# Projection bias put into PSUM by a TensorE row-selecting matmul instead of ScalarE seed copies

A Trainium2 kernel in raw Bass, reviewed for correctness before it was run.

## The reference

~~~python
import numpy as np
import jax
import jax.numpy as jnp
def _softmax(x, axis=-1):
    return jax.nn.softmax(x, axis=axis)
def _gelu(x):
    return jax.nn.gelu(x, approximate=True)
def _silu(x):
    return jax.nn.silu(x)
def _sigmoid(x):
    return jax.nn.sigmoid(x)
def _layernorm(x, axis=-1, eps=1e-05):
    m = jnp.mean(x, axis=axis, keepdims=True)
    v = jnp.var(x, axis=axis, keepdims=True)
    return (x - m) / jnp.sqrt(v + eps)
def _scatter_add(tgt, idx, src, axis=0):
    return tgt.at[idx].add(src)
def _segment_sum(src, seg, n):
    return jax.ops.segment_sum(src, seg, n)
kernel_name = 'mk_adj_resnorm_d1_adj_r2_c05e53'
def setup_inputs(seed: int=0):
    np.random.seed(seed)
    _w = jnp.asarray
    def _rec_inputs():
        import jax
        import jax.numpy as jnp
        _gk = jax.random.key(seed)
        x = -0.0004039 + 1 * jax.random.normal(jax.random.fold_in(_gk, 1), (32, 256, 384), jnp.float32)
        _a = jax.random.bernoulli(jax.random.fold_in(_gk, 2), 0.03125, (32, 256, 256))
        _af = _a.astype(jnp.float32)
        adj = _af
        return (x, adj)
    x, adj = _rec_inputs()
    def _L0_gnn_setup():
        import jax, jax.numpy as jnp
        import numpy as np
        B, L, H = (8, 1024, 384)
        LN_EPS = 1e-12
        key = jax.random.key(seed)
        ks = jax.random.split(key, 10)
        hidden_state = jax.random.normal(ks[0], (B, L, H), dtype=jnp.float32)
        adjacency = jax.random.randint(ks[1], (B, L, L), 0, 2).astype(jnp.float32)
        bound = 1.0 / np.sqrt(H)
        W_left = jax.random.normal(ks[2], (H, H), dtype=jnp.float32) * np.sqrt(2.0 / (H + H))
        b_left = jax.random.uniform(ks[3], (H,), minval=-bound, maxval=bound, dtype=jnp.float32)
        W_self = jax.random.normal(ks[4], (H, H), dtype=jnp.float32) * np.sqrt(2.0 / (H + H))
        b_self = jax.random.uniform(ks[5], (H,), minval=-bound, maxval=bound, dtype=jnp.float32)
        W_right = jax.random.normal(ks[6], (H, H), dtype=jnp.float32) * np.sqrt(2.0 / (H + H))
        b_right = jax.random.uniform(ks[7], (H,), minval=-bound, maxval=bound, dtype=jnp.float32)
        gamma = jnp.ones((H,), dtype=jnp.float32)
        beta = jnp.zeros((H,), dtype=jnp.float32)
        return {'hidden_state': hidden_state, 'adjacency': adjacency, 'W_left': W_left, 'b_left': b_left, 'W_self': W_self, 'b_self': b_self, 'W_right': W_right, 'b_right': b_right, 'gamma': gamma, 'beta': beta}
    _L0_gnn_all = _L0_gnn_setup()
    _L0_gnn_in = {k: v for k, v in _L0_gnn_all.items() if k in ('W_left', 'b_left', 'W_self', 'b_self', 'W_right', 'b_right', 'gamma', 'beta')}
    del _L0_gnn_all
    return {'x': x, 'adj': adj, 'L0_gnn_W_left': _L0_gnn_in['W_left'], 'L0_gnn_b_left': _L0_gnn_in['b_left'], 'L0_gnn_W_self': _L0_gnn_in['W_self'], 'L0_gnn_b_self': _L0_gnn_in['b_self'], 'L0_gnn_W_right': _L0_gnn_in['W_right'], 'L0_gnn_b_right': _L0_gnn_in['b_right'], 'L0_gnn_gamma': _L0_gnn_in['gamma'], 'L0_gnn_beta': _L0_gnn_in['beta']}
def reference(x, adj, L0_gnn_W_left, L0_gnn_b_left, L0_gnn_W_self, L0_gnn_b_self, L0_gnn_W_right, L0_gnn_b_right, L0_gnn_gamma, L0_gnn_beta):
    import jax
    import jax.numpy as jnp
    def _L0_gnn_ref(hidden_state, adjacency, W_left, b_left, W_self, b_self, W_right, b_right, gamma, beta):
        import jax, jax.numpy as jnp
        import numpy as np
        B, L, H = (8, 1024, 384)
        LN_EPS = 1e-12
        h = hidden_state
        d = h.shape[-1]
        n = h.shape[1]
        u = jnp.einsum('bld,bmd->blm', h, h) / jnp.sqrt(jnp.asarray(d, h.dtype))
        p = jax.nn.softmax(u, axis=-1)
        delta = p * adjacency
        attn = delta / (jnp.sum(delta, axis=2, keepdims=True) + 1e-10)
        h_left = jnp.einsum('bld,ed->ble', h, W_left) + b_left
        h_self = jnp.einsum('bld,ed->ble', h, W_self) + b_self
        h_right = jnp.einsum('bld,ed->ble', h, W_right) + b_right
        i = jnp.arange(n)[:, None]
        j = jnp.arange(n)[None, :]
        attn_left = jnp.where(j > i, attn, 0.0)
        attn_right = jnp.where(j < i, attn, 0.0)
        diag_a = jnp.diagonal(attn, axis1=1, axis2=2)
        ctx = jnp.einsum('blm,bmd->bld', attn_left, h_left) + diag_a[..., None] * h_self + jnp.einsum('blm,bmd->bld', attn_right, h_right)
        mu = jnp.mean(ctx, axis=-1, keepdims=True)
        var = jnp.mean(jnp.square(ctx - mu), axis=-1, keepdims=True)
        o = (ctx - mu) / jnp.sqrt(var + LN_EPS) * gamma + beta
        return jax.nn.relu(o)
    x = _layernorm(x + _L0_gnn_ref(x, adj, L0_gnn_W_left, L0_gnn_b_left, L0_gnn_W_self, L0_gnn_b_self, L0_gnn_W_right, L0_gnn_b_right, L0_gnn_gamma, L0_gnn_beta), axis=-1)
    return x
_drawn_inputs = setup_inputs
def setup_inputs(seed=0):
    import zlib
    import numpy as np
    out = dict(_drawn_inputs(seed))
    spreads = {'L0_gnn_gamma': (1.0, 0.2), 'L0_gnn_beta': (0.0, 0.1)}
    factors = {'L0_gnn_b_self': 8.0}
    for name, (base, spread) in spreads.items():
        noise = np.random.default_rng([zlib.crc32(name.encode()), seed]).standard_normal(out[name].shape)
        drawn = base * np.exp(spread * noise) if base else spread * noise
        out[name] = jnp.asarray(drawn.astype(out[name].dtype))
    for name, factor in factors.items():
        out[name] = (out[name] * factor).astype(out[name].dtype)
    return out
~~~

## The kernel before

This version passed the check below.

~~~python
from contextlib import ExitStack
import concourse.bass as bass
from concourse import mybir
P = 128
UNROLL = 4
F32 = mybir.dt.float32
F32R = mybir.dt.float32r
ALU = mybir.AluOpType
ACT = mybir.ActivationFunctionType
AX = mybir.AxisListType.X
LN1_EPS = 1e-12
LN2_EPS = 1e-5
SUM_EPS = 1e-10
class Batch:
    def __init__(self, turn, u):
        self.turn, self.u = turn, u
        self.b = UNROLL * turn + u if isinstance(turn, int) else None
    def plus(self, d):
        return Batch(self.turn, self.u + d)
    def exists(self, batches):
        return self.b is None or 0 <= self.b < batches
    def n(self, per, c=0):
        return self.turn * (UNROLL * per) + (self.u * per + c)
    def slot(self, ring):
        return self.u % ring
    def loads(self, ring, c=0):
        return self.turn * (16 * UNROLL // ring) + 16 * (self.u // ring + c)
def every_batch(eng, batches, one):
    turns = batches // UNROLL
    for u in range(UNROLL):
        one(Batch(0, u))
    with eng.Fori(1, turns - 1) as turn:
        for u in range(UNROLL):
            one(Batch(turn, u))
    for u in range(UNROLL):
        one(Batch(turns - 1, u))
def gnn_resnorm(nc, x, x_t, adj, wt_left, b_left, wt_self, b_self, wt_right, b_right, gamma, beta, out):
    BATCHES, L, H = x.shape
    T = L // P
    C = H // P
    assert T == 2 and C == 3 and BATCHES % UNROLL == 0
    SCALE = 1.0 / float(H) ** 0.5
    LEFT, RIGHT, SELF = range(3)
    WARM_UP = 16
    GROUPS = [(LEFT, 0), (RIGHT, 0), (LEFT, 1), (RIGHT, 1), (SELF, 0), (SELF, 1)]
    NG, NSPLIT, PBANKS = 6, 4, 4
    BANK = 512
    ONE = H
    HE = H + 2
    BLOCKS = [(0, 0), (1, 1), (1, 0), (0, 1)]
    FULL, MASK_LEFT, MASK_RIGHT = range(3)
    ATTEND = [
        [(MASK_LEFT, 0, 0), (MASK_RIGHT, 0, 1), (FULL, 2, 2)],
        [(FULL, 3, 1), (MASK_LEFT, 1, 2), (MASK_RIGHT, 1, 3)],
    ]
    with ExitStack() as ctx:
        def sb(name, shape, dt=F32):
            return ctx.enter_context(nc.sbuf_tensor(name, shape, dt))
        def psum(name, shape):
            return ctx.enter_context(nc.psum_tensor(name, shape, F32))
        def sem(name):
            return ctx.enter_context(nc.semaphore(name))
        ident = sb("ident", [P, P])
        zeros = sb("zeros", [P, HE], F32R)
        minus_half = sb("minus_half", [P, 2 * T])
        w_raw = [sb(f"w_raw{w}", [P, C, H]) for w in range(3)]
        w_hi = [sb(f"w_hi{w}", [P, C, H], F32R) for w in range(3)]
        w_lo = [sb(f"w_lo{w}", [P, C, H], F32R) for w in range(3)]
        bias = [sb(f"bias{w}", [P, HE]) for w in range(3)]
        gamma_sb = sb("gamma_sb", [P, H])
        beta_sb = sb("beta_sb", [P, H])
        x_sb = [sb(f"x_sb{i}", [P, T, H]) for i in range(UNROLL)]
        xt_sb = [sb(f"xt_sb{i}", [P, C, L]) for i in range(UNROLL)]
        adj_sb = [sb(f"adj_sb{i}", [P, T, L]) for i in range(UNROLL)]
        xt_hi = [sb(f"xt_hi{i}", [P, C, L], F32R) for i in range(2)]
        xt_lo = [sb(f"xt_lo{i}", [P, C, L], F32R) for i in range(2)]
        z_sum = [sb(f"z_sum{i}", [P, T]) for i in range(2)]
        diag = [sb(f"diag{i}", [P, T]) for i in range(2)]
        y_sb = [sb(f"y_sb{i}", [P, T, H]) for i in range(2)]
        out_sb = [sb(f"out_sb{i}", [P, T, H]) for i in range(2)]
        row_max = sb("row_max", [P, T])
        neg_max = sb("neg_max", [P, T])
        delta = sb("delta", [P, T, L])
        on_diag = sb("on_diag", [P, T, P])
        dt_full = sb("dt_full", [P, 2, T * T, P], F32R)
        dt_left = sb("dt_left", [P, 2, T, P], F32R)
        dt_right = sb("dt_right", [P, 2, T, P], F32R)
        proj_hi = sb("proj_hi", [P, NSPLIT, HE], F32R)
        proj_lo = sb("proj_lo", [P, NSPLIT, HE], F32R)
        stats1 = sb("stats1", [P, T, 6])
        stats2 = sb("stats2", [P, T, 6])
        moments = sb("moments", [P, 2 * T, 2])
        denom = sb("denom", [P, T])
        eps = sb("eps", [P, 2 * T])
        var_eps = sb("var_eps", [P, 2 * T])
        rstd = sb("rstd", [P, 2 * T])
        shift = sb("shift", [P, 2 * T])
        normed = sb("normed", [P, T, H])
        scaled = sb("scaled", [P, T, H])
        shifted = sb("shifted", [P, T, H])
        ps_scores = psum("ps_scores", [P, T, L])
        ps_dt = psum("ps_dt", [P, T * T, P])
        ps_proj = [psum(f"ps_proj{i}", [P, BANK]) for i in range(PBANKS)]
        ps_ctx = psum("ps_ctx", [P, T, BANK])
        x_loaded = [sem(f"x_loaded{i}") for i in range(UNROLL)]
        xt_loaded = [sem(f"xt_loaded{i}") for i in range(UNROLL)]
        adj_loaded = [sem(f"adj_loaded{i}") for i in range(UNROLL)]
        w_loaded = [sem(f"w_loaded{w}") for w in range(3)]
        biases_loaded = sem("biases_loaded")
        vectors_loaded = sem("vectors_loaded")
        stored = [sem(f"stored{i}") for i in range(2)]
        ident_zeroed = sem("ident_zeroed")
        ident_ready = sem("ident_ready")
        minus_half_ready = sem("minus_half_ready")
        zeros_ready = sem("zeros_ready")
        ones_ready = sem("ones_ready")
        moments_ready = sem("moments_ready")
        w_hi_ready = sem("w_hi_ready")
        w_lo_ready = [sem(f"w_lo_ready{w}") for w in range(3)]
        banks_opened = sem("banks_opened")
        scores_ready = sem("scores_ready")
        dt_ready = sem("dt_ready")
        proj_ready = sem("proj_ready")
        ctx_ready = sem("ctx_ready")
        xt_hi_ready = sem("xt_hi_ready")
        neg_max_ready = sem("neg_max_ready")
        exp_ready = sem("exp_ready")
        dt_hi_ready = sem("dt_hi_ready")
        proj_hi_ready = sem("proj_hi_ready")
        proj_seeded = sem("proj_seeded")
        ctx_seeded = sem("ctx_seeded")
        normed_ready = sem("normed_ready")
        out_ready = sem("out_ready")
        xt_lo_ready = sem("xt_lo_ready")
        row_max_ready = sem("row_max_ready")
        delta_ready = sem("delta_ready")
        diag_ready = sem("diag_ready")
        dt_lo_ready = sem("dt_lo_ready")
        proj_lo_ready = sem("proj_lo_ready")
        stats1_ready = sem("stats1_ready")
        moments1_ready = sem("moments1_ready")
        denom_ready = sem("denom_ready")
        eps_ready = sem("eps_ready")
        var_eps_ready = sem("var_eps_ready")
        shift_ready = sem("shift_ready")
        y_ready = sem("y_ready")
        stats2_ready = sem("stats2_ready")
        moments2_ready = sem("moments2_ready")
        triangles_ready = sem("triangles_ready")
        rstd_ready = sem("rstd_ready")
        scaled_ready = [sem(f"scaled_ready{t}") for t in range(T)]
        shifted_ready = [sem(f"shifted_ready{t}") for t in range(T)]
        x_rows = x.rearrange("b (t p) h -> b p t h", p=P)
        xt_rows = x_t.rearrange("b (c p) l -> b p c l", p=P)
        adj_rows = adj.rearrange("b (t p) m -> b p t m", p=P)
        out_rows = out.rearrange("b (t p) h -> b p t h", p=P)
        def bank(at, g):
            assert UNROLL * NG % PBANKS == 0
            return (at.u * NG + g) % PBANKS
        block = ctx.enter_context(nc.Block())
        @block.sync
        def _(sp):
            def load(b, slot):
                sp.dma_start(xt_sb[slot][:], xt_rows[b]).then_inc(xt_loaded[slot], 16)
                sp.dma_start(x_sb[slot][:], x_rows[b]).then_inc(x_loaded[slot], 16)
                sp.dma_start(adj_sb[slot][:], adj_rows[b]).then_inc(adj_loaded[slot], 16)
            sp.dma_start(xt_sb[0][:], xt_rows[0]).then_inc(xt_loaded[0], 16)
            biases = (b_left, b_right, b_self)
            for w, wt in ((LEFT, wt_left), (RIGHT, wt_right), (SELF, wt_self)):
                sp.dma_start(w_raw[w][:], wt.rearrange("(c p) e -> p c e", p=P)).then_inc(w_loaded[w], 16)
                if w == LEFT:
                    for v in range(3):
                        sp.dma_start(bias[v][:, 0:H], biases[v].partition_broadcast(P)).then_inc(biases_loaded, 16)
                    sp.dma_start(adj_sb[0][:], adj_rows[0]).then_inc(adj_loaded[0], 16)
            for to, vector in ((gamma_sb, gamma), (beta_sb, beta)):
                sp.dma_start(to[:], vector.partition_broadcast(P)).then_inc(vectors_loaded, 16)
            sp.dma_start(x_sb[0][:], x_rows[0]).then_inc(x_loaded[0], 16)
            for b in range(1, UNROLL):
                load(b, b)
            def store(at):
                sp.wait_ge(out_ready, at.n(T, T))
                sp.dma_start(out_rows[at.n(1)], out_sb[at.slot(2)][:]).then_inc(stored[at.slot(2)], 16)
            def one(at):
                ahead, behind = at.plus(2), at.plus(-2)
                if behind.exists(BATCHES):
                    if ahead.exists(BATCHES):
                        sp.wait_ge(y_ready, behind.n(T, T))
                        load(ahead.n(1), ahead.slot(UNROLL))
                    store(behind)
            every_batch(sp, BATCHES, one)
            end = Batch(BATCHES // UNROLL, 0)
            store(end.plus(-2))
            store(end.plus(-1))
            for s in stored:
                sp.wait_ge(s, 16 * (BATCHES // 2))
        @block.tensor
        def _(pe):
            def product(to, pairs, seeded):
                passes = [(s[i], m[j]) for s, m in pairs for i, j in ((0, 0), (0, 1), (1, 0))]
                for k, (stationary, moving) in enumerate(passes):
                    mm = nc.tensor.matmul(to, stationary, moving, start=(k == 0 and not seeded),
                                          stop=(k == len(passes) - 1), skip_group_check=seeded)
                return mm
            def xt(at, c, a, b):
                par = at.slot(2)
                return xt_hi[par][:, c, a:b], xt_lo[par][:, c, a:b]
            def scores(at):
                pe.wait_ge(xt_lo_ready, at.n(1, 1))
                if at.b != 0:
                    pe.wait_ge(delta_ready, at.n(1, 0))
                for t in range(T):
                    mm = product(ps_scores[:, t, :], [(xt(at, c, t * P, (t + 1) * P), xt(at, c, 0, L)) for c in range(C)], False)
                mm.then_inc(scores_ready, 1)
            def project(at, g):
                w, t = GROUPS[g]
                if at.b == 0 and t == 0:
                    pe.wait_ge(w_lo_ready[w], 1)
                pe.wait_ge(proj_seeded, at.n(NG, g + 1))
                product(ps_proj[bank(at, g)][:, 0:H],
                        [(xt(at, c, t * P, (t + 1) * P), (w_hi[w][:, c, :], w_lo[w][:, c, :])) for c in range(C)],
                        True).then_inc(proj_ready, 1)
            def turn_delta(at):
                pe.wait_ge(delta_ready, at.n(1, 1))
                if at.b != 0:
                    pe.wait_ge(dt_lo_ready, at.n(1, 0))
                for i, (m, t) in enumerate(BLOCKS):
                    mm = nc.tensor.transpose(ps_dt[:, i, :], delta[:, t, m * P:(m + 1) * P], ident[:])
                mm.then_inc(dt_ready, 1)
            def attend(at, t):
                if t == 0:
                    pe.wait_ge(triangles_ready, at.n(2, 2))
                pe.wait_ge(ctx_seeded, at.n(T, t + 1))
                from_ = (dt_full, dt_left, dt_right)
                for which, blk, g in ATTEND[t]:
                    pe.wait_ge(proj_lo_ready, at.n(NSPLIT, g + 1))
                    hi, lo = (from_[which][:, half, blk, :] for half in range(2))
                    m_hi, m_lo = proj_hi[:, g, :], proj_lo[:, g, :]
                    for s, m in ((hi, m_hi), (hi, m_lo), (lo, m_hi)):
                        mm = nc.tensor.matmul(ps_ctx[:, t, 0:HE], s, m, start=False, stop=True, skip_group_check=True)
                mm.then_inc(ctx_ready, 1)
            pe.wait_ge(zeros_ready, 1)
            for to in (*(p[:, 0:HE] for p in ps_proj), *(ps_ctx[:, t, 0:HE] for t in range(T))):
                mm = nc.tensor.matmul(to, zeros[:, 0:P], zeros[:], start=True, stop=True)
            mm.then_inc(banks_opened, 1)
            pe.wait_ge(ident_ready, 1)
            for _ in range(WARM_UP):
                nc.tensor.transpose(ps_dt[:, 0, :], ident[:], ident[:])
            first = Batch(0, 0)
            scores(first)
            def one(at):
                nxt = at.plus(1)
                project(at, 0)
                project(at, 1)
                turn_delta(at)
                project(at, 2)
                project(at, 3)
                project(at, 4)
                project(at, 5)
                if nxt.exists(BATCHES):
                    scores(nxt)
                for t in range(T):
                    attend(at, t)
            every_batch(pe, BATCHES, one)
        @block.scalar
        def _(act):
            def split_xt(at):
                act.wait_ge(xt_loaded[at.slot(UNROLL)], at.loads(UNROLL, 1))
                nc.scalar.activation(xt_hi[at.slot(2)][:], xt_sb[at.slot(UNROLL)][:], ACT.Copy).then_inc(xt_hi_ready, 1)
            def exps(at):
                act.wait_ge(row_max_ready, at.n(1, 1))
                nc.scalar.activation(neg_max[:], row_max[:], ACT.Copy, scale=-SCALE).then_inc(neg_max_ready, 1)
                act.wait_ge(neg_max_ready, at.n(1, 1))
                for t in range(T):
                    nc.scalar.activation(ps_scores[:, t, :], ps_scores[:, t, :], ACT.Exp, bias=neg_max[:, t:t + 1],
                                         scale=SCALE, accum_out=z_sum[at.slot(2)][:, t:t + 1]).then_inc(exp_ready, 1)
            def seed_proj(at, g):
                w, _ = GROUPS[g]
                if g >= PBANKS:
                    act.wait_ge(proj_lo_ready, at.n(NSPLIT, g - PBANKS + 1))
                elif at.b != 0 and g + 2 < NSPLIT:
                    act.wait_ge(proj_lo_ready, at.n(NSPLIT, g + 2 + 1 - NSPLIT))
                elif at.b != 0:
                    act.wait_ge(ctx_seeded, at.n(T, g + 2 + 1 - NSPLIT - T))
                to = HE if w == SELF else H
                nc.scalar.activation(ps_proj[bank(at, g)][:, 0:to], bias[w][:, 0:to], ACT.Copy).then_inc(proj_seeded, 1)
            def split_proj(at, g):
                act.wait_ge(proj_ready, at.n(NG, g + 1))
                nc.scalar.activation(proj_hi[:, g, 0:H], ps_proj[bank(at, g)][:, 0:H], ACT.Copy).then_inc(proj_hi_ready, 1)
            def split_delta(at):
                act.wait_ge(dt_ready, at.n(1, 1))
                nc.scalar.activation(dt_full[:, 0, :, :], ps_dt[:], ACT.Copy).then_inc(dt_hi_ready, 1)
            def seed_ctx(at, t):
                act.wait_ge(proj_ready, at.n(NG, NSPLIT + t + 1))
                if t == 0:
                    act.wait_ge(diag_ready, at.n(T, T))
                nc.scalar.activation(ps_ctx[:, t, 0:HE], ps_proj[bank(at, NSPLIT + t)][:, 0:HE], ACT.Copy,
                                     scale=diag[at.slot(2)][:, t:t + 1]).then_inc(ctx_seeded, 1)
            def normalise(at):
                act.wait_ge(shift_ready, at.n(1, 1))
                for t in range(T):
                    nc.scalar.activation(normed[:, t, :], ps_ctx[:, t, 0:H], ACT.Identity, bias=shift[:, t:t + 1],
                                         scale=rstd[:, t:t + 1]).then_inc(normed_ready, 1)
            def outputs(at):
                act.wait_ge(shift_ready, at.n(1, 2))
                if at.plus(-2).exists(BATCHES):
                    act.wait_ge(stored[at.slot(2)], at.loads(2, 0))
                for t in range(T):
                    nc.scalar.activation(out_sb[at.slot(2)][:, t, :], y_sb[at.slot(2)][:, t, :], ACT.Identity,
                                         bias=shift[:, T + t:T + t + 1], scale=rstd[:, T + t:T + t + 1]
                                         ).then_inc(out_ready, 1)
            first = Batch(0, 0)
            split_xt(first)
            act.wait_ge(banks_opened, 1)
            act.wait_ge(ones_ready, 1)
            act.wait_ge(w_loaded[LEFT], 16)
            nc.scalar.activation(w_hi[LEFT][:], w_raw[LEFT][:], ACT.Copy).then_inc(w_hi_ready, 1)
            act.wait_ge(biases_loaded, 3 * 16)
            for g in range(PBANKS):
                seed_proj(first, g)
            for w in (RIGHT, SELF):
                act.wait_ge(w_loaded[w], 16)
                nc.scalar.activation(w_hi[w][:], w_raw[w][:], ACT.Copy).then_inc(w_hi_ready, 1)
            exps(first)
            def one(at):
                nxt = at.plus(1)
                before, second = at.plus(-1), at.plus(-2)
                split_proj(at, 0)
                if before.exists(BATCHES):
                    normalise(before)
                split_proj(at, 1)
                split_delta(at)
                seed_proj(at, 4)
                seed_proj(at, 5)
                split_proj(at, 2)
                if nxt.exists(BATCHES):
                    split_xt(nxt)
                    seed_proj(nxt, 0)
                split_proj(at, 3)
                if second.exists(BATCHES):
                    outputs(second)
                seed_ctx(at, 0)
                if nxt.exists(BATCHES):
                    seed_proj(nxt, 1)
                    seed_proj(nxt, 2)
                seed_ctx(at, 1)
                if nxt.exists(BATCHES):
                    seed_proj(nxt, 3)
                    exps(nxt)
            every_batch(act, BATCHES, one)
            end = Batch(BATCHES // UNROLL, 0)
            normalise(end.plus(-1))
            outputs(end.plus(-2))
            outputs(end.plus(-1))
        @block.vector
        def _(dve):
            def split_xt(at):
                dve.wait_ge(xt_hi_ready, at.n(1, 1))
                nc.vector.tensor_tensor(xt_lo[at.slot(2)][:], xt_sb[at.slot(UNROLL)][:],
                                        xt_hi[at.slot(2)][:].bitcast(F32), ALU.subtract).then_inc(xt_lo_ready, 1)
            def maxima(at):
                dve.wait_ge(scores_ready, at.n(1, 1))
                nc.vector.reduce_max(row_max[:], ps_scores[:], AX).then_inc(row_max_ready, 1)
            def deltas(at):
                dve.wait_ge(adj_loaded[at.slot(UNROLL)], at.loads(UNROLL, 1))
                dve.wait_ge(exp_ready, at.n(T, T))
                nc.vector.tensor_tensor(delta[:], ps_scores[:], adj_sb[at.slot(UNROLL)][:], ALU.mult).then_inc(delta_ready, 1)
            def diagonal(at):
                dve.wait_ge(delta_ready, at.n(1, 1))
                for t in range(T):
                    nc.vector.scalar_tensor_tensor(on_diag[:, t, :], delta[:, t, t * P:(t + 1) * P], 1.0, ident[:],
                                                   ALU.mult, ALU.mult, accum_out=diag[at.slot(2)][:, t:t + 1]
                                                   ).then_inc(diag_ready, 1)
            def split_proj(at, g):
                dve.wait_ge(proj_hi_ready, at.n(NSPLIT, g + 1))
                nc.vector.tensor_tensor(proj_lo[:, g, 0:H], ps_proj[bank(at, g)][:, 0:H],
                                        proj_hi[:, g, 0:H].bitcast(F32), ALU.subtract).then_inc(proj_lo_ready, 1)
            def split_delta(at):
                dve.wait_ge(dt_hi_ready, at.n(1, 1))
                nc.vector.tensor_tensor(dt_full[:, 1, :, :], ps_dt[:], dt_full[:, 0, :, :].bitcast(F32),
                                        ALU.subtract).then_inc(dt_lo_ready, 1)
            def context_stats(at, t):
                dve.wait_ge(ctx_ready, at.n(T, t + 1))
                nc.vector.bn_stats(stats1[:, t, :], ps_ctx[:, t, 0:H]).then_inc(stats1_ready, 1)
            def norm_variances(at):
                dve.wait_ge(stats1_ready, at.n(T, T))
                nc.vector.scalar_tensor_tensor(denom[:], z_sum[at.slot(2)][:], SUM_EPS, ps_ctx[:, :, ONE], ALU.mult, ALU.add
                                               ).then_inc(denom_ready, 1)
                for t in range(T):
                    nc.vector.bn_aggr(moments[:, t, :], stats1[:, t, :]).then_inc(moments1_ready, 1)
                dve.wait_ge(denom_ready, at.n(1, 1))
                nc.vector.scalar_tensor_tensor(eps[:, 0:T], denom[:], LN1_EPS, denom[:], ALU.mult, ALU.mult
                                               ).then_inc(eps_ready, 1)
            def norm_var_eps(at, moments1, moments2):
                dve.wait_ge(moments1_ready, moments1)
                if moments2 is not None:
                    dve.wait_ge(moments2_ready, moments2)
                dve.wait_ge(eps_ready, moments1_eps(at))
                nc.vector.tensor_tensor(var_eps[:], moments[:, :, 1], eps[:], ALU.add).then_inc(var_eps_ready, 1)
            def moments1_eps(at):
                return at.n(1, 1)
            def norm_shift(at):
                dve.wait_ge(rstd_ready, at.n(1, 1))
                nc.vector.scalar_tensor_tensor(shift[:], moments[:, :, 0], -1.0, rstd[:], ALU.mult, ALU.mult
                                               ).then_inc(shift_ready, 1)
            def residual(at, t):
                dve.wait_ge(shifted_ready[t], at.n(1, 1))
                if t == 0:
                    dve.wait_ge(x_loaded[at.slot(UNROLL)], at.loads(UNROLL, 1))
                nc.vector.scalar_tensor_tensor(y_sb[at.slot(2)][:, t, :], shifted[:, t, :], 0.0, x_sb[at.slot(UNROLL)][:, t, :],
                                               ALU.max, ALU.add).then_inc(y_ready, 1)
            def residual_stats(at, t):
                dve.wait_ge(y_ready, at.n(T, t + 1))
                nc.vector.bn_stats(stats2[:, t, :], y_sb[at.slot(2)][:, t, :]).then_inc(stats2_ready, 1)
            def residual_moments(at):
                for t in range(T):
                    nc.vector.bn_aggr(moments[:, T + t, :], stats2[:, t, :]).then_inc(moments2_ready, 1)
            def split_weight(w):
                dve.wait_ge(w_hi_ready, w + 1)
                nc.vector.tensor_tensor(w_lo[w][:], w_raw[w][:], w_hi[w][:].bitcast(F32), ALU.subtract
                                        ).then_inc(w_lo_ready[w], 1)
            nc.vector.memset(zeros[:].bitcast(F32), 0.0).then_inc(zeros_ready, 1)
            nc.vector.memset(bias[SELF][:, ONE:ONE + 1], 1.0)
            nc.vector.memset(bias[SELF][:, ONE + 1:HE], 0.0).then_inc(ones_ready, 1)
            nc.vector.memset(proj_hi[:, :, ONE:ONE + 1].bitcast(F32), 1.0)
            nc.vector.memset(proj_hi[:, :, ONE + 1:HE].bitcast(F32), 0.0)
            nc.vector.memset(proj_lo[:, :, ONE:HE].bitcast(F32), 0.0)
            nc.vector.memset(eps[:], LN2_EPS)
            nc.vector.memset(moments[:], 1.0).then_inc(moments_ready, 1)
            first = Batch(0, 0)
            split_xt(first)
            split_weight(LEFT)
            split_weight(RIGHT)
            maxima(first)
            dve.wait_ge(moments_ready, 1)
            deltas(first)
            dve.wait_ge(ident_ready, 1)
            def one(at):
                before, second = at.plus(-1), at.plus(-2)
                nxt = at.plus(1)
                if before.exists(BATCHES):
                    context_stats(before, 1)
                    norm_variances(before)
                    norm_var_eps(before, before.n(T, T), second.n(T, T) if second.exists(BATCHES) else None)
                diagonal(at)
                if before.exists(BATCHES):
                    norm_shift(before)
                split_proj(at, 0)
                split_proj(at, 1)
                split_delta(at)
                if before.exists(BATCHES):
                    residual(before, 0)
                    residual_stats(before, 0)
                split_proj(at, 2)
                if nxt.exists(BATCHES):
                    split_xt(nxt)
                if before.exists(BATCHES):
                    residual(before, 1)
                    residual_stats(before, 1)
                    dve.wait_ge(stats2_ready, before.n(T, T))
                split_proj(at, 3)
                if before.exists(BATCHES):
                    residual_moments(before)
                if nxt.exists(BATCHES):
                    maxima(nxt)
                context_stats(at, 0)
                if nxt.exists(BATCHES):
                    deltas(nxt)
            every_batch(dve, BATCHES, one)
            end = Batch(BATCHES // UNROLL, 0)
            before, second = end.plus(-1), end.plus(-2)
            context_stats(before, 1)
            norm_variances(before)
            norm_var_eps(before, before.n(T, T), second.n(T, T))
            norm_shift(before)
            for t in range(T):
                residual(before, t)
                residual_stats(before, t)
            dve.wait_ge(stats2_ready, before.n(T, T))
            residual_moments(before)
            dve.wait_ge(moments2_ready, before.n(T, T))
            nc.vector.tensor_tensor(var_eps[:], moments[:, :, 1], eps[:], ALU.add).then_inc(var_eps_ready, 1)
            norm_shift(end)
        @block.gpsimd
        def _(pool):
            nc.gpsimd.memset(ident[:], 0.0).then_inc(ident_zeroed, 1)
            nc.gpsimd.memset(minus_half[:], -0.5).then_inc(minus_half_ready, 1)
            pool.wait_ge(ident_zeroed, 1)
            nc.gpsimd.affine_select(out=ident[:], in_=ident[:], compare_op=ALU.not_equal, fill=1.0, base=0,
                                    pattern=[[-1, P]], channel_multiplier=1).then_inc(ident_ready, 1)
            pool.wait_ge(minus_half_ready, 1)
            pool.wait_ge(w_hi_ready, SELF + 1)
            nc.gpsimd.tensor_tensor(w_lo[SELF][:], w_raw[SELF][:], w_hi[SELF][:].bitcast(F32), ALU.subtract
                                    ).then_inc(w_lo_ready[SELF], 1)
            pool.wait_ge(vectors_loaded, 2 * 16)
            def triangles(at):
                blocks = dt_full[:, :, 0:T, :].bitcast(F32).rearrange("p h t l -> p h (t l)")
                for to, sign in ((dt_left, 1), (dt_right, -1)):
                    nc.gpsimd.affine_select(out=to[:].rearrange("p h t l -> p h (t l)"), in_=blocks, compare_op=ALU.is_gt, fill=0.0, base=0,
                                            pattern=[[0, 2], [0, T], [-sign, P]], channel_multiplier=sign
                                            ).then_inc(triangles_ready, 1)
            def power(at):
                pool.wait_ge(var_eps_ready, at.n(1, 1))
                nc.gpsimd.tensor_tensor(rstd[:], var_eps[:], minus_half[:], ALU.pow).then_inc(rstd_ready, 1)
            def gamma_of(at, t):
                pool.wait_ge(normed_ready, at.n(T, t + 1))
                nc.gpsimd.tensor_tensor(scaled[:, t, :], normed[:, t, :], gamma_sb[:], ALU.mult).then_inc(scaled_ready[t], 1)
            def beta_of(at, t):
                pool.wait_ge(scaled_ready[t], at.n(1, 1))
                nc.gpsimd.tensor_tensor(shifted[:, t, :], scaled[:, t, :], beta_sb[:], ALU.add).then_inc(shifted_ready[t], 1)
            def one(at):
                before = at.plus(-1)
                if before.exists(BATCHES):
                    power(before)
                    gamma_of(before, 0)
                    beta_of(before, 0)
                pool.wait_ge(dt_lo_ready, at.n(1, 1))
                if before.exists(BATCHES):
                    gamma_of(before, 1)
                triangles(at)
                if before.exists(BATCHES):
                    beta_of(before, 1)
            every_batch(pool, BATCHES, one)
            end = Batch(BATCHES // UNROLL, 0)
            power(end.plus(-1))
            for t in range(T):
                gamma_of(end.plus(-1), t)
                beta_of(end.plus(-1), t)
            pool.wait_ge(out_ready, end.plus(-2).n(T, T))
            power(end)
_INS = ["x", "x_t", "adj", "L0_gnn_W_left", "L0_gnn_b_left", "L0_gnn_W_self", "L0_gnn_b_self", "L0_gnn_W_right",
        "L0_gnn_b_right", "L0_gnn_gamma", "L0_gnn_beta"]
def kernel(**inputs):
    import numpy as _np
    import concourse.bacc as _bacc
    from concourse import mybir as _mybir
    from concourse.bass_utils import run_bass_kernel_spmd as _run
    nc = _bacc.Bacc("TRN2", target_bir_lowering=False, num_devices=1)
    arrays, args = {}, []
    for name in _INS:
        a = _np.asarray(inputs["x" if name == "x_t" else name])
        a = _np.ascontiguousarray(a.swapaxes(-1, -2) if "_W_" in name or name == "x_t" else a)
        arrays[f"in_{name}"] = a
        args.append(nc.dram_tensor(f"in_{name}", a.shape, _mybir.dt.from_np(a.dtype), kind="ExternalInput").ap())
    shape = arrays["in_x"].shape
    out = nc.dram_tensor("out_dram", shape, _mybir.dt.float32, kind="ExternalOutput").ap()
    gnn_resnorm(nc, *args, out)
    r = _run(nc, [arrays], core_ids=[0])
    return r.results[0]["out_dram"]
~~~

## The change

The projection banks used to be seeded with the bias by six ScalarE copies per batch, after which TensorE accumulated onto the seed. The new version lets TensorE open each projection group itself: a stationary `pick_rows`, with ones in rows 0 and 32 and zeros elsewhere, is multiplied with `bias_rows`, whose row 0 holds the rounded bias and whose row 32 holds the rounding remainder, so that every output row receives their sum. This takes the seed copies off ScalarE and removes a ScalarE-to-TensorE handshake per group. TensorE now waits directly on the readers of the bank it is about to overwrite.

~~~diff
--- before.py
+++ after.py
@@ -46,8 +46,9 @@
     NG, NSPLIT, PBANKS = 6, 4, 4
     BANK = 512
     ONE = H
     HE = H + 2
+    HALF = 32
     BLOCKS = [(0, 0), (1, 1), (1, 0), (0, 1)]
     FULL, MASK_LEFT, MASK_RIGHT = range(3)
     ATTEND = [
         [(MASK_LEFT, 0, 0), (MASK_RIGHT, 0, 1), (FULL, 2, 2)],
@@ -66,8 +67,10 @@
         w_raw = [sb(f"w_raw{w}", [P, C, H]) for w in range(3)]
         w_hi = [sb(f"w_hi{w}", [P, C, H], F32R) for w in range(3)]
         w_lo = [sb(f"w_lo{w}", [P, C, H], F32R) for w in range(3)]
         bias = [sb(f"bias{w}", [P, HE]) for w in range(3)]
+        pick_rows = sb("pick_rows", [P, P], F32R)
+        bias_rows = [sb(f"bias_rows{w}", [P, HE], F32R) for w in range(3)]
         gamma_sb = sb("gamma_sb", [P, H])
         beta_sb = sb("beta_sb", [P, H])
         x_sb = [sb(f"x_sb{i}", [P, T, H]) for i in range(UNROLL)]
         xt_sb = [sb(f"xt_sb{i}", [P, C, L]) for i in range(UNROLL)]
@@ -112,8 +115,9 @@
         ident_zeroed = sem("ident_zeroed")
         ident_ready = sem("ident_ready")
         minus_half_ready = sem("minus_half_ready")
         zeros_ready = sem("zeros_ready")
+        pick_zeroed = sem("pick_zeroed")
         ones_ready = sem("ones_ready")
         moments_ready = sem("moments_ready")
         w_hi_ready = sem("w_hi_ready")
         w_lo_ready = [sem(f"w_lo_ready{w}") for w in range(3)]
@@ -126,9 +130,10 @@
         neg_max_ready = sem("neg_max_ready")
         exp_ready = sem("exp_ready")
         dt_hi_ready = sem("dt_hi_ready")
         proj_hi_ready = sem("proj_hi_ready")
-        proj_seeded = sem("proj_seeded")
+        bias_hi_ready = sem("bias_hi_ready")
+        bias_lo_ready = sem("bias_lo_ready")
         ctx_seeded = sem("ctx_seeded")
         normed_ready = sem("normed_ready")
         out_ready = sem("out_ready")
         xt_lo_ready = sem("xt_lo_ready")
@@ -214,9 +219,19 @@
             def project(at, g):
                 w, t = GROUPS[g]
                 if at.b == 0 and t == 0:
                     pe.wait_ge(w_lo_ready[w], 1)
-                pe.wait_ge(proj_seeded, at.n(NG, g + 1))
+                if at.b == 0 and t == 0:
+                    pe.wait_ge(bias_lo_ready, w + 1)
+                if g >= PBANKS:
+                    pe.wait_ge(proj_lo_ready, at.n(NSPLIT, g - PBANKS + 1))
+                elif at.b != 0 and g + 2 < NSPLIT:
+                    pe.wait_ge(proj_lo_ready, at.n(NSPLIT, g + 2 + 1 - NSPLIT))
+                elif at.b != 0:
+                    pe.wait_ge(ctx_seeded, at.n(T, g + 2 + 1 - NSPLIT - T))
+                to = HE if w == SELF else H
+                nc.tensor.matmul(ps_proj[bank(at, g)][:, 0:to], pick_rows[:], bias_rows[w][:, 0:to], start=True, stop=False,
+                                 skip_group_check=True)
                 product(ps_proj[bank(at, g)][:, 0:H],
                         [(xt(at, c, t * P, (t + 1) * P), (w_hi[w][:, c, :], w_lo[w][:, c, :])) for c in range(C)],
                         True).then_inc(proj_ready, 1)
             def turn_delta(at):
@@ -238,9 +253,9 @@
                     for s, m in ((hi, m_hi), (hi, m_lo), (lo, m_hi)):
                         mm = nc.tensor.matmul(ps_ctx[:, t, 0:HE], s, m, start=False, stop=True, skip_group_check=True)
                 mm.then_inc(ctx_ready, 1)
             pe.wait_ge(zeros_ready, 1)
-            for to in (*(p[:, 0:HE] for p in ps_proj), *(ps_ctx[:, t, 0:HE] for t in range(T))):
+            for to in (ps_ctx[:, t, 0:HE] for t in range(T)):
                 mm = nc.tensor.matmul(to, zeros[:, 0:P], zeros[:], start=True, stop=True)
             mm.then_inc(banks_opened, 1)
             pe.wait_ge(ident_ready, 1)
             for _ in range(WARM_UP):
@@ -272,18 +287,8 @@
                 act.wait_ge(neg_max_ready, at.n(1, 1))
                 for t in range(T):
                     nc.scalar.activation(ps_scores[:, t, :], ps_scores[:, t, :], ACT.Exp, bias=neg_max[:, t:t + 1],
                                          scale=SCALE, accum_out=z_sum[at.slot(2)][:, t:t + 1]).then_inc(exp_ready, 1)
-            def seed_proj(at, g):
-                w, _ = GROUPS[g]
-                if g >= PBANKS:
-                    act.wait_ge(proj_lo_ready, at.n(NSPLIT, g - PBANKS + 1))
-                elif at.b != 0 and g + 2 < NSPLIT:
-                    act.wait_ge(proj_lo_ready, at.n(NSPLIT, g + 2 + 1 - NSPLIT))
-                elif at.b != 0:
-                    act.wait_ge(ctx_seeded, at.n(T, g + 2 + 1 - NSPLIT - T))
-                to = HE if w == SELF else H
-                nc.scalar.activation(ps_proj[bank(at, g)][:, 0:to], bias[w][:, 0:to], ACT.Copy).then_inc(proj_seeded, 1)
             def split_proj(at, g):
                 act.wait_ge(proj_ready, at.n(NG, g + 1))
                 nc.scalar.activation(proj_hi[:, g, 0:H], ps_proj[bank(at, g)][:, 0:H], ACT.Copy).then_inc(proj_hi_ready, 1)
             def split_delta(at):
@@ -310,14 +315,14 @@
                                          ).then_inc(out_ready, 1)
             first = Batch(0, 0)
             split_xt(first)
             act.wait_ge(banks_opened, 1)
-            act.wait_ge(ones_ready, 1)
+            act.wait_ge(ones_ready, 3)
             act.wait_ge(w_loaded[LEFT], 16)
             nc.scalar.activation(w_hi[LEFT][:], w_raw[LEFT][:], ACT.Copy).then_inc(w_hi_ready, 1)
             act.wait_ge(biases_loaded, 3 * 16)
-            for g in range(PBANKS):
-                seed_proj(first, g)
+            for w in range(3):
+                nc.scalar.activation(bias_rows[w][:], bias[w][:], ACT.Copy).then_inc(bias_hi_ready, 1)
             for w in (RIGHT, SELF):
                 act.wait_ge(w_loaded[w], 16)
                 nc.scalar.activation(w_hi[w][:], w_raw[w][:], ACT.Copy).then_inc(w_hi_ready, 1)
             exps(first)
@@ -328,24 +333,17 @@
                 if before.exists(BATCHES):
                     normalise(before)
                 split_proj(at, 1)
                 split_delta(at)
-                seed_proj(at, 4)
-                seed_proj(at, 5)
                 split_proj(at, 2)
                 if nxt.exists(BATCHES):
                     split_xt(nxt)
-                    seed_proj(nxt, 0)
                 split_proj(at, 3)
                 if second.exists(BATCHES):
                     outputs(second)
                 seed_ctx(at, 0)
-                if nxt.exists(BATCHES):
-                    seed_proj(nxt, 1)
-                    seed_proj(nxt, 2)
                 seed_ctx(at, 1)
                 if nxt.exists(BATCHES):
-                    seed_proj(nxt, 3)
                     exps(nxt)
             every_batch(act, BATCHES, one)
             end = Batch(BATCHES // UNROLL, 0)
             normalise(end.plus(-1))
@@ -418,18 +416,27 @@
                 dve.wait_ge(w_hi_ready, w + 1)
                 nc.vector.tensor_tensor(w_lo[w][:], w_raw[w][:], w_hi[w][:].bitcast(F32), ALU.subtract
                                         ).then_inc(w_lo_ready[w], 1)
             nc.vector.memset(zeros[:].bitcast(F32), 0.0).then_inc(zeros_ready, 1)
-            nc.vector.memset(bias[SELF][:, ONE:ONE + 1], 1.0)
-            nc.vector.memset(bias[SELF][:, ONE + 1:HE], 0.0).then_inc(ones_ready, 1)
+            nc.vector.memset(pick_rows[:].bitcast(F32), 0.0).then_inc(pick_zeroed, 1)
+            for w in range(3):
+                nc.vector.memset(bias[w][:, ONE:ONE + 1], 1.0)
+                nc.vector.memset(bias[w][:, ONE + 1:HE], 0.0).then_inc(ones_ready, 1)
+            dve.wait_ge(pick_zeroed, 1)
+            for row in (0, HALF):
+                nc.vector.memset(pick_rows[row:row + 1, :].bitcast(F32), 1.0)
             nc.vector.memset(proj_hi[:, :, ONE:ONE + 1].bitcast(F32), 1.0)
             nc.vector.memset(proj_hi[:, :, ONE + 1:HE].bitcast(F32), 0.0)
             nc.vector.memset(proj_lo[:, :, ONE:HE].bitcast(F32), 0.0)
             nc.vector.memset(eps[:], LN2_EPS)
             nc.vector.memset(moments[:], 1.0).then_inc(moments_ready, 1)
             first = Batch(0, 0)
             split_xt(first)
             split_weight(LEFT)
+            dve.wait_ge(bias_hi_ready, 3)
+            for w in range(3):
+                low = bias_rows[w][HALF:2 * HALF, :]
+                nc.vector.tensor_tensor(low, bias[w][HALF:2 * HALF, :], low.bitcast(F32), ALU.subtract).then_inc(bias_lo_ready, 1)
             split_weight(RIGHT)
             maxima(first)
             dve.wait_ge(moments_ready, 1)
             deltas(first)
~~~

## The check

The check is the build for the chip, then a run in the instruction-level simulator with its race detector on. The run must end, and the outputs must be finite and agree with the reference within bounds. The ways it can end:

A. it passes
B. a data race: two accesses to the same memory (SBUF, PSUM or DRAM) that nothing orders, a PSUM bank conflict among them
C. a semaphore race: a wait that different increments can meet, or an increment or clear that is not ordered with a wait and can change what the wait sees
D. deadlock or hang: instructions wait on each other for ever, whether the build finds the cycle, the simulator stops, or the run times out
E. NaN or inf turns up in an output or on the way
F. wrong values: finite, but they differ from the reference by more than the check allows
G. a read of memory that was never written or still holds another tile's data, or an access out of bounds
H. the build refuses the kernel: no space, an operand or instruction that the hardware rules do not allow, or a check of the builder such as low-precision accumulation
I. the chip stops the program with an error

## The review, before the run

**Bank reuse in `ps_proj` (highest risk).** The bank is `(6u + g) % 4`. TensorE now overwrites it with `start=True`, so it must wait for that bank's last reader.
- g=4 and g=5 reuse the banks of g=0 and g=1 in the same batch. The waits are `proj_lo_ready` ≥ 4b+1 and 4b+2. VectorE's `split_proj` is the last reader, and it follows ScalarE's read through `proj_hi_ready`.
- g=0 and g=1 of batch b reuse the banks of g=2 and g=3 of batch b-1. The waits are 4b-1 and 4b, which are exactly those two increments.
- g=2 and g=3 reuse the banks that `seed_ctx` read. The waits are `ctx_seeded` ≥ 2b-1 and 2b, which is correct.
- Batch 0 skips the cross-batch waits, and nothing has used the banks yet.

**Deadlock.** For g=0..3 the waits are already met, because `attend` of the previous batch waited for the same counts. For g=4 and g=5 TensorE waits on `split_proj(at, 0)` and `split_proj(at, 1)`. Those need `project(at, 0)` and `project(at, 1)`, and through `normalise(before)` and `norm_shift(before)` only the earlier `attend`. There is no cycle.

At start-up, ScalarE needs `banks_opened`, `ones_ready` and DMAs before it makes `bias_rows`. VectorE's wait `bias_hi_ready, 3` comes after `split_weight(LEFT)`, whose producer ScalarE issues earlier. There is no cycle there either.

**Orderings the removed ScalarE waits might have supplied.**
- `split_proj` overwriting `proj_hi` is covered by `proj_ready`, which TensorE raises after `attend(before)`.
- `split_delta` is covered by `dt_ready`.
- `split_xt(nxt)` is covered by `proj_ready` for g=2 of the current batch.
- `exps` writing `z_sum` is covered by `row_max_ready`.
- `seed_ctx` overwriting `ps_ctx` is covered by `diag_ready`, after `norm_variances(before)`.
- `outputs(second)` still precedes `seed_ctx(at, 0)`, which protects `shift`, `rstd` and `y_sb`.

**New constants.**
- `pick_rows`: the full memset and the row memsets are separated by `dve.wait_ge(pick_zeroed, 1)`. The row memsets carry no increment, but `bias_lo_ready` comes from a later VectorE instruction. The passing version relied on the same pattern for the first `bias[SELF]` memset and for the `proj_hi` columns.
- `bias_rows`: ScalarE writes all 128 partitions, VectorE waits for all three copies and then rewrites rows 32..63. TensorE waits `bias_lo_ready, w + 1` at the first use of each weight, and LEFT, RIGHT, SELF match the increment order.
- `bias` columns 384 and 385 are now set for all three weights, and `ones_ready, 3` matches three increments. `biases_loaded` waits for the full 48, so nothing unwritten is read.

**Values.** The output is row 0 (hi) plus row 32 (bias minus hi). Other rows are finite and multiplied by zero. Column `ONE` of SELF gives 1 + 0, so the denominator column is exact. The bias keeps hi and lo parts, as the other operands do.

**PSUM flags.** The Trainium skill's page "PSUM — Partial Sum Buffer" says `first_mm` clears the bits of the whole bank over the written quadrants and then overwrites. The opening matmul covers `0:to`, and the product accumulates over `0:H` with `start=False`. Each `ps_proj` is its own bank, so no other group loses bits. `ps_ctx` is still opened by the zero matmul, so its ScalarE seed still accumulates.

**Legality.** The in-place subtraction has both SBUF inputs at partition 32, so they share a quadrant. The F32R memsets go through an F32 bitcast, as `zeros` already did. SBUF grows by about 5 KiB per partition, and the semaphore count rises by two.

**Least trusted place.** The opening matmul has `stop=False` over 386 columns while the closing product covers 384, so columns 384 and 385 are never formally stopped before `seed_ctx` reads them. `skip_group_check=True` stands on every matmul of the group, and the skill says the stop flag has no effect on hardware.

Chances: A 88, B 4, C 1, D 1, E 1, F 2, G 1, H 2, I 0.
Forecast: A

## The result

The version failed with a data race.

~~~text
RaceCondition: Single-core race (core 0)
WRITE(ps_ctx) without proper synchronization with prior op READ(ps_ctx) which is Activation instruction #23, but this WRITE is only synchronized with Activation instructions through #22.
Prior Instruction I-1780 : ACT Activation wait:S[shift_ready]>=1 out=[dt.float32@normed_set:[[768, 128], [1, 384]]] in=[dt.float32@ps_ctx_set:[[1024, 128], [1, 384]], dt.float32@shift_set:[[4, 128], [1, 1]], dt.float32@rstd_set:[[4, 128], [1, 1]], 0] func=ActivationFunctionType.Identity  update:S[normed_ready]++1
Current Instruction I-1794 : ACT Activation wait:S[diag_ready]>=4 out=[dt.float32@ps_ctx_set:[[1024, 128], [1, 386]]] in=[dt.float32@ps_proj2_set:[[512, 128], [1, 386]], 0, dt.float32@diag1_set:[[2, 128], [1, 1]], 0] func=ActivationFunctionType.Copy  update:S[ctx_seeded]++1
~~~

## The repair

A later version passed the same check. Against the failing version:

~~~diff
--- before.py
+++ after.py
@@ -295,6 +295,8 @@
                 act.wait_ge(dt_ready, at.n(1, 1))
                 nc.scalar.activation(dt_full[:, 0, :, :], ps_dt[:], ACT.Copy).then_inc(dt_hi_ready, 1)
             def seed_ctx(at, t):
+                if at.b != 0:
+                    act.wait_ge(normed_ready, at.n(T, t + 1 - T))
                 act.wait_ge(proj_ready, at.n(NG, NSPLIT + t + 1))
                 if t == 0:
                     act.wait_ge(diag_ready, at.n(T, T))
~~~

## Why

**The fault.** ScalarE reads `ps_ctx[:, t, 0:H]` in `normalise(before)` and later, in the same trip, overwrites `ps_ctx[:, t, 0:HE]` in `seed_ctx(at, t)`. Both run on ScalarE. The checker does not take program order as ordering here: it wants a semaphore chain from the read's completion to the write.

Before the change a chain existed, although no line was written for it. `seed_proj(at, 4)` followed `normalise(before)` on ScalarE and raised `proj_seeded`. `project(at, 4)` waited for it with `pe.wait_ge(proj_seeded, at.n(NG, g + 1))` and then raised `proj_ready`. `seed_ctx(at, 0)` waits for that `proj_ready`. So the wait proved that a ScalarE instruction later than `normalise` had finished. Deleting the seed copies deleted this chain.

**The arithmetic.** ScalarE's activations can be counted from the start:
- `split_xt` is 1, `w_hi[LEFT]` is 2, the three `bias_rows` are 3 to 5, the other two `w_hi` are 6 and 7, and `exps(first)` is 8 to 10.
- Batch 0: `split_proj` 0 and 1 are 11 and 12, `split_delta` is 13, `split_proj` 2 is 14, `split_xt` is 15, `split_proj` 3 is 16, the two `seed_ctx` are 17 and 18, and `exps` is 19 to 21.
- Batch 1: `split_proj(at, 0)` is 22 and `normalise(before)` is 23 and 24. `split_proj(at, 1)` is 25.

`seed_ctx` of batch 1, t=0, waits `proj_ready` ≥ 6+5 = 11, which `project(at, 4)` raises. That matmul group now waits `proj_lo_ready` ≥ 4+1 = 5. VectorE's `split_proj(at, 0)` raises the fifth after waiting `proj_hi_ready` ≥ 5, which is activation 22. The other wait, `diag_ready` ≥ 4, goes back through `delta_ready` and `exp_ready`, to activation 21. So the write is ordered through #22 and the read is #23, as the tool says. The write's operands `ps_proj2` and `diag1` fit batch 1: (6+4) % 4 = 2 and slot 1.

The t=1 pair is still ordered by this count. `proj_ready` ≥ 12 comes from `project(at, 5)`, which waits `proj_lo_ready` ≥ 6, which follows activation 25, later than 24.

**The repair.** `act.wait_ge(normed_ready, at.n(T, t + 1 - T))` waits for 2b + t - 1. `normalise` of batch b-1 brings `normed_ready` to 2(b-1) + t + 1, the same number. ScalarE waits on its own earlier increment, so no deadlock can come of it. `if at.b != 0:` skips batch 0, where nothing has been normalised. This is a real ordering of the reported pair, and not a silenced check. The t=1 wait is redundant by the count above. The repair has no other lines.

**Not settled.** The tool printed one race. Batches after 1 have the same gap at t=0 by the same formulas, but no run shows it separately.

## On a chip

Nothing shown establishes harm. The Trainium skill's page on TensorE calls ScalarE's queue strict FIFO, and by the count six activations lie between the read and the write, so an actual overwrite of unread data looks unlikely. Its VectorE page measures a same-engine read after a write without a semaphore; this write-after-read case was not run on a chip.

## The review in hindsight

The review looked in the right section, the orderings that the removed ScalarE waits might have supplied. The wrong step is: "`seed_ctx` overwriting `ps_ctx` is covered by `diag_ready`, after `norm_variances(before)`."

That closes only the VectorE readers, `context_stats` and `norm_variances`. `ps_ctx` has a third reader, `normalise`, on ScalarE itself: `nc.scalar.activation(normed[:, t, :], ps_ctx[:, t, 0:H], ACT.Identity, ...)`. The review did not ask what proves it finished. It named `normalise(before)` only in the deadlock paragraph.

Two things in the code would have shown the gap. First, `normed_ready` is waited on only by GpSimd's `gamma_of`, and nothing in that chain returns to `seed_ctx(at, 0)` in time: `diag_ready` and `proj_lo_ready` for g=0 are both raised before VectorE reaches `residual(before, 0)`. Second, following `project(at, 4)`'s new wait `proj_lo_ready` back to ScalarE ends at `split_proj(at, 0)`, which stands two lines above `normalise(before)`. The old wait ended at `seed_proj(at, 4)`, below it. The kernel also guards a same-engine dependency explicitly elsewhere, as in `act.wait_ge(neg_max_ready, at.n(1, 1))`, a hint that program order alone was not enough. The review gave B a chance of 4.

## What to carry to other kernels

When an instruction that signals another engine is removed, list every earlier instruction on its own engine whose completion that signal also proved, and find a new chain for each. Follow each replacement wait back to the exact instruction on the first engine, and compare its position with the accesses to be covered; here the chain ended one instruction too early. List all readers of a reused PSUM buffer, those on the writing engine included, since the race detector here wanted a semaphore chain between them too.
